# A change to a kernel

A Trainium2 kernel in Tile for eight cores. Each change is traced through the code before it is run; then its result is given, and at the end why.

## The inputs

From the reference program:

~~~python
kernel_name = 'mk_decoder_postln_d1_seqx_r8_68d850'
~~~

The reference program's inputs, by name, type and shape, before any split over the cores:

~~~text
x: bfloat16 [64, 64, 128]
ctx_768: bfloat16 [64, 64, 96]
L0_attn_g1: bfloat16 [128]
L0_attn_Wq: bfloat16 [1024, 128]
L0_attn_Wkv: bfloat16 [128, 128]
L0_attn_Wout: bfloat16 [128, 1024]
L0_attn_g2: bfloat16 [128]
L0_xattn_Wq: bfloat16 [128, 1024]
L0_xattn_Wk: bfloat16 [96, 1024]
L0_xattn_Wv: bfloat16 [96, 1024]
L0_xattn_Wo: bfloat16 [1024, 128]
L0_xattn_bo: bfloat16 [128]
L0_ffn_Wr: bfloat16 [8, 128]
L0_ffn_br: bfloat16 [8]
L0_ffn_Wl1: bfloat16 [8, 128, 512]
L0_ffn_bl1: bfloat16 [8, 512]
L0_ffn_Wl2: bfloat16 [8, 256, 128]
L0_ffn_bl2: bfloat16 [8, 128]
L0_ffn_biases_N: bfloat16 [8]
~~~

## The kernel

This version passes the check below. Parts that the changes do not touch are left out, as marked.

~~~python
import numpy as np
import ml_dtypes
from contextlib import ExitStack
from concourse import mybir, bass
from concourse.kernels.custom_comms.mesh import tile_mesh_allgather_device
BF = mybir.dt.bfloat16
FH = mybir.dt.float16
F32 = mybir.dt.float32
AF = mybir.ActivationFunctionType
OP = mybir.AluOpType
AX = mybir.AxisListType
ET = mybir.EngineType
ALL = ("core_a", "core_b", "hbm")
G = 4
HP = 8
MASK = -30000.0
SC2 = 2.0 ** 20
NBANK = 7
ACTX = (1, 3, 5)
RPRIO = 200
SPLITS = ((0, 256), (256, 256))
PE, ACT, DVE, POOL = "PE", "ACT", "DVE", "POOL"
C_ID, C_MQ, C_SE, C_PQ, C_SQ, CW = 0, 128, 192, 704, 960, 1984
def input_shard_spec():
    return {
        "x": (ALL, None, None),
        "ctx_768": (ALL, None, None),
        "L0_xattn_Wq": (None, ALL),
        "L0_xattn_Wk": (None, ALL),
        "L0_xattn_Wv": (None, ALL),
        "L0_xattn_Wo": (ALL, None),
    }
def _consts():
    c = np.zeros((128, CW), np.float32)
    p = np.arange(128)
    h2 = p // 64
    c[:, 0:128] = np.eye(128)
    i64 = p % 64
    c[:, C_MQ:C_MQ + 64] = np.where(np.arange(64)[None, :] > i64[:, None], MASK, 0.0)
    c[:, C_SE:C_SE + 512] = (p % 32)[:, None] == (np.arange(512) // 64)[None, :]
    for t in range(8):
        c[:, C_PQ + 32 * t:C_PQ + 32 * t + 32] = (np.arange(32)[None, :] % 16) == 2 * t + h2[:, None]
        c[:, C_SQ + 128 * t:C_SQ + 128 * t + 128] = SC2 ** 0.5 * ((p[:, None] % 16) == 2 * t + h2[None, :])
    return c.astype(np.float16)
def _consts_bf():
    c = np.zeros((128, 257), np.float32)
    p = np.arange(128)
    c[:, 0:128] = np.eye(128)
    c[:, 128:256] = (p[:, None] // 64) == (p[None, :] // 64)
    c[:, 256] = -1.0 * ((p % 32) >= 16)
    return c.astype(ml_dtypes.bfloat16)
class Bank:
    def __init__(self, name, dt=F32, cls=None):
        self.name, self.dt, self.cls, self.users, self.left, self.t = name, dt, cls, 0, 0, None
    def __getitem__(self, k):
        return self.t[k]
class Lazy:
    def __init__(self, mk):
        self.mk, self.t = mk, None
    def __getitem__(self, k):
        if self.t is None:
            self.t = self.mk()
        return self.t[k]
class Plan:
    HOP, SAME = 0.2, 0.12
    FILL = 0.8
    RES = 0.3
    QUOTA = dict(pm=4, bg=2, pq=3, ffn=5)
    def __init__(self):
        self.ops = []
        self.writers = {}
    def load(self, key, t):
        self.writers.setdefault(key, []).append(("t", t))
    def op(self, engs, fn, r=(), w=(), banks=(), prio=None, lat=0.0):
        if isinstance(engs, tuple):
            engs = [engs]
        deps, t0 = [], 0.0
        for k in r:
            assert k in self.writers, k
            for x in self.writers[k]:
                if isinstance(x, tuple):
                    t0 = max(t0, x[1])
                else:
                    deps.append(x)
        i = len(self.ops)
        for b in banks:
            b.users += 1
        self.ops.append(dict(engs=engs, fn=fn, deps=deps, t0=t0, banks=banks, prio=i if prio is None else prio, lat=lat,
                             name=w[0] if w else ""))
        for k in w:
            self.writers.setdefault(k, []).append(i)
        return i
    def chain(self, eng, steps, r=(), w=(), banks=(), prio=None):
        i = None
        for n, (cost, fn) in enumerate(steps):
            last = n == len(steps) - 1
            key = f"chain{len(self.ops)}"
            i = self.op((eng, cost), lambda e, fn=fn: fn(), r=r, w=w if last else [key], banks=banks, prio=prio)
            r = [key]
        return i
    def run(self, alloc, warm):
        ops = self.ops
        free = {PE: 0.0, ACT: 0.0, DVE: 0.0, POOL: 0.0}
        banks = [0.0] * NBANK
        for o in ops:
            for b in o["banks"]:
                b.left = b.users
        end, eng_of = {}, {}
        held = dict.fromkeys(self.QUOTA, 0)
        todo = set(range(len(ops)))
        order = []
        while todo:
            cand = []
            for i in todo:
                o = ops[i]
                if any(d not in end for d in o["deps"]):
                    continue
                new = [b for b in o["banks"] if b.left == b.users]
                if len(new) > len(banks) or any(b.cls and held[b.cls] >= self.QUOTA[b.cls] for b in new):
                    continue
                bt = sorted(banks)[len(new) - 1] + self.HOP if new else 0.0
                opts = []
                for e, c in o["engs"]:
                    s = max([free[e], o["t0"], bt] + [end[d] + ((0.0 if e == PE else self.SAME) if eng_of[d] == e else self.HOP) for d in o["deps"]])
                    opts.append((round(s + (c - o["engs"][0][1]), 2), e, c, s))
                k, e, c, s = min(opts)
                cand.append(((k, o["prio"], i), i, e, c, s, new))
            best = min(cand)[:] if cand else None
            if best is not None:
                _, i, e, c, s, new = best
                for x in sorted(cand, key=lambda x: x[0][1:]):
                    if x[2] == e and x[0][1] < best[0][1] and x[4] < s + self.RES * c:
                        best = x
                        break
            assert best is not None, "out of banks"
            _, i, e, c, s, new = best
            todo.remove(i)
            o = ops[i]
            o["start"], o["eng"], o["cost"] = s, e, c
            free[e] = s + c
            end[i] = s + c + o["lat"]
            eng_of[i] = e
            banks.sort()
            for b in new:
                banks.pop(0)
                if b.cls:
                    held[b.cls] += 1
            for b in o["banks"]:
                b.left -= 1
                if b.left == 0:
                    banks.append(end[i])
                    if b.cls:
                        held[b.cls] -= 1
            order.append((i, e, new, s))
        last = 1.0
        for i, e, new, s in order:
            if e == PE:
                warm(int((s - last) * (self.FILL if s < 20.0 else 0.0) / 0.27))
                last = s + dict(ops[i]["engs"])[PE]
            for b in new:
                b.t = alloc(b)
            ops[i]["fn"](e)
        return max(end.values())
def pe_t(*cols):
    return 0.04 + sum(max(c, 64) for c in cols) / 1900.0
def kernel(tc, ins, outs):
    nc = tc.nc
    out = outs[0]
    groups = [list(range(8))]
    V, S, T, P = nc.vector, nc.scalar, nc.tensor, nc.gpsimd
    ENG = {PE: T, ACT: S, DVE: V, POOL: P}
    with ExitStack() as es:
        es.enter_context(nc.allow_low_precision(reason="16-bit operands"))
        cp = es.enter_context(tc.sbuf_pool(name="const", bufs=1))
        pb = es.enter_context(tc.psum_pool(name="pbig", bufs=NBANK))
        wk = es.enter_context(tc.sbuf_pool(name="work", bufs=8))
        pw_ = es.enter_context(tc.psum_pool(name="pwarm", bufs=1))
        wtile = cp.tile([128, 512], BF, name="wtile")
        V.memset(wtile[:], 0.0)
        wbank = pw_.tile([128, 512], F32, name="wbank")
        def warm(k):
            for _ in range(k):
                T.matmul(wbank[:], lhsT=wtile[:, 0:128], rhs=wtile[:], start=True, stop=True)
        pl = Plan()
        def alloc(b):
            return pb.tile([128, 512 if b.dt == F32 else 1024], b.dt, tag="bank", name=b.name)
        def sb_(name, shape, dt):
            return cp.tile(shape, dt, name=name)
        S.preload_act_table_set("natural_log_exp_and_others")
        xs = sb_("xs", [128, G, 128], BF)
        for hf in range(2):
# ... lines 192 to 198 left out
        ch = sb_("ch", [128, CW], FH)
# ... lines 200 to 212 left out
        P.dma_start(out=xq[:], in_=ins["L0_xattn_Wq"][:, :])
        xkv = sb_("xkv", [96, 2, 128], BF)
        P.dma_start(out=xkv[:, 0, :], in_=ins["L0_xattn_Wk"][:, :])
        P.dma_start(out=xkv[:, 1, :], in_=ins["L0_xattn_Wv"][:, :])
        xo = sb_("xo", [128, 128], BF)
        P.dma_start(out=xo[:], in_=ins["L0_xattn_Wo"][:, :])
        nc.sync.dma_start(out=ch[:, 128:C_SQ], in_=cht[:, 128:C_SQ])
        nc.sync.dma_start(out=ch[:, C_SQ:CW], in_=cht[:, C_SQ:CW])
        maskq = ch[:, C_MQ:C_MQ + 64]
        ctx = sb_("ctx", [128, G, 96], BF)
        nc.sync.dma_start(out=ctx[:], in_=ins["ctx_768"].rearrange("b s d -> (b s) d").rearrange("(g p) d -> p g d", p=128))
        wo = sb_("wo", [128, 1024], BF)
        nc.sync.dma_start(out=wo[:], in_=ins["L0_attn_Wout"][:, :])
        g2b = sb_("g2b", [128, 128], BF)
        nc.sync.dma_start(out=g2b[:], in_=ins["L0_attn_g2"].rearrange("(a d) -> a d", a=1).to_broadcast([128, 128]))
        bnb = sb_("bnb", [128, 8], BF)
        nc.sync.dma_start(out=bnb[:], in_=ins["L0_ffn_biases_N"].rearrange("(a d) -> a d", a=1).to_broadcast([128, 8]))
        bor = sb_("bor", [1, 136], BF)
        nc.sync.dma_start(out=bor[:, 0:128], in_=ins["L0_xattn_bo"].rearrange("(a d) -> a d", a=1))
        nc.sync.dma_start(out=bor[:, 128:136], in_=ins["L0_ffn_br"].rearrange("(a d) -> a d", a=1))
        bl2 = sb_("bl2", [8, 128], BF)
        nc.sync.dma_start(out=bl2[:], in_=ins["L0_ffn_bl2"][:, :])
        w1 = sb_("w1", [128, 8, 512], BF)
        w1b = sb_("w1b", [128, 8, 512], BF)
        w1a = sb_("w1a", [128, 8, 512], FH)
        w2 = sb_("w2", [128, 8, 2, 128], BF)
        for key, t in dict(xs0=2.4, xs1=3.0, cb=2.7, idh=2.9, rows=4.6, wkv=3.0, wq0=3.8, wq1=4.4, xw=5.4, ch=5.0, csq=5.8, ctx=6.5, wo=7.3, vec=9.0,
                           w1=18.0, w2=21.0).items():
            pl.load(key, t)
        ones1 = sb_("ones1", [1, 128], BF)
        epst = sb_("epst", [128, 1], F32)
        half = sb_("half", [128, 4], F32)
        kbd = sb_("kbd", [128, 8, 2, 64], FH)
        vbd = sb_("vbd", [128, 8, 2, 64], FH)
        mineAB = sb_("mineAB", [128, 4, 128], FH)
        nm32 = sb_("nm32", [128, 16, 32], FH)
        P.memset(ones1[:], 1.0)
# ... lines 250 to 252 left out
        P.memset(half[:], -0.5)
        P.memset(mineAB[:], 0.0)
        P.memset(kbd[:], 0.0)
        P.memset(vbd[:], 0.0)
        P.memset(nm32[:], 0.0)
        pl.load("zero", 2.0)
        uid = [0]
        def tmp(shape, dt, nm="t"):
            uid[0] += 1
            return sb_(f"{nm}{uid[0]}", shape, dt)
        def rot(shape, dt, tag, bufs):
            return Lazy(lambda: wk.tile(shape, dt, tag=tag, name=tag, bufs=bufs))
        def copy(e, dst, src):
            if e == ACT:
                S.copy(dst, src)
            else:
                ENG[e].tensor_copy(dst, src)
        def rstd_op(var_fn, n, r, w):
            rs = tmp([128, n], F32, "rs")
            lv = tmp([128, n], F32, "lv")
            s1 = {ACT: lambda: S.activation(lv[:], var_fn(), AF.Ln, bias=epst[:]),
                  POOL: lambda: P.tensor_scalar(lv[:], var_fn(), 1e-5, None, OP.add)}
            s2 = {ACT: lambda: S.activation(rs[:], lv[:], AF.Exp, scale=-0.5),
                  POOL: lambda: P.tensor_tensor(rs[:], lv[:], half[:, 0:n], OP.pow)}
            return rs, lambda e, prio=None: pl.chain(e, [(0.19 if e == ACT else 0.18, s1[e]), (0.1 if e == ACT else 0.35 + 0.16 * n, s2[e])],
                                                     r=r, w=w, prio=prio)
        tab = []
        xn = sb_("xn", [128, G, 128], FH)
        mvs = sb_("mvs", [128, G, 2], F32)
# ... lines 282 to 304 left out
            def f(e):
                for j, g in enumerate(gs):
                    T.transpose(bk[:, 128 * j:128 * j + 128], xn[:, g, :], ident)
# ... lines 308 to 310 left out
        def prep_rows():
            bk = Bank("pr", BF)
            def f(e, bk=bk):
                T.transpose(bk[:, 0:41], rows[:], identb[0:41, 0:41])
            pl.op((PE, pe_t(64)), f, r=["rows", "cb"], w=["prows"], banks=[bk])
            def f(e, bk=bk):
                V.tensor_copy(colsf[:, 0:41], bk[:, 0:41])
                V.tensor_copy(wrT[:], bk[:, 33:41])
            pl.op((DVE, 0.25), f, r=["prows"], w=["colsf"], banks=[bk])
        def prep_weights():
            bk1 = Bank("pw", BF)
            def f(e):
                T.transpose(bk1[:, 128:256], wkv[:], identb)
            pl.op((PE, pe_t(128)), f, r=["wkv", "cb"], w=["pwkv"], banks=[bk1])
            def f(e):
                V.tensor_copy(wkvT[:, 0:2, :], bk1[:, 128:192].unsqueeze(1).to_broadcast([128, 2, 64]))
                V.tensor_copy(wkvT[:, 2, :], bk1[:, 192:256])
# ... lines 328 to 330 left out
                def f(e, bk2=bk2, k=k):
                    for t in range(4):
                        T.transpose(bk2[:, 128 * t:128 * t + 128], wq[:, 4 * k + t, :], identb)
# ... lines 334 to 353 left out
        def prep_v(hf):
            bs = slice(4 * hf, 4 * hf + 4)
            def f(e):
                for a in range(2):
                    P.tensor_copy(xnD[:, bs, a, :], xnT[:, 256 * hf:256 * hf + 256].rearrange("p (b j) -> p b j", b=4))
            pl.op((POOL, 0.6), f, r=[f"xnT{hf}"], w=[f"xnD{hf}"])
            bk = Bank("pv")
            def f(e):
                for b in range(4):
                    T.matmul(bk[:, 64 * b:64 * b + 64], lhsT=xnD[:, 4 * hf + b].rearrange("p a j -> p (a j)"), rhs=wkvT[:, 2, :], start=True, stop=True)
            pl.op((PE, pe_t(256)), f, r=[f"xnD{hf}", "wkvT"], w=[f"pv{hf}"], banks=[bk])
            for h in range(2):
                r = slice(64 * h, 64 * h + 64)
                pl.op([(ACT, 0.27), (DVE, 0.33)], lambda e, r=r, h=h: copy(e, vbd[r, bs, h, :], bk[r, 0:256].rearrange("p (b d) -> p b d", b=4)),
                      r=[f"pv{hf}", "zero"], w=[f"vbd{hf}"], banks=[bk])
        def prep_q(hf):
            hs = slice(256 * hf, 256 * hf + 256)
            q2s = []
            for u in range(4):
                bq = Bank("pq", cls="pq")
                q2 = rot([128, 2, 256], BF, "q2s", 5)
                def f(e, u=u, bq=bq):
                    for i in range(2):
                        T.matmul(bq[:, 256 * i:256 * i + 256], lhsT=wqT[:, 2 * u + i, :], rhs=xnT[:, hs], start=True, stop=True)
                pl.op((PE, pe_t(256, 256)), f, r=[f"wqT{u // 2}", f"xnT{hf}"], w=[f"pq{hf}{u}"], banks=[bq])
                qv = lambda u=u: q_sb[:, 2 * u:2 * u + 2, hs]
                pl.op([(ACT, 0.48), (DVE, 0.6)], lambda e, bq=bq, qv=qv: copy(e, qv(), bq[:].rearrange("p (t i) -> p t i", t=2)),
                      r=[f"pq{hf}{u}"], w=[f"q{hf}"], banks=[bq])
                pl.op([(DVE, 0.34), (POOL, 1.1)], lambda e, qv=qv, q2=q2: ENG[e].tensor_tensor(q2[:], qv(), qv(), OP.mult),
                      r=[f"q{hf}"], w=[f"qq{hf}"])
                q2s.append(q2)
            pnq = Bank("pnq")
            qn = sb_(f"qn{hf}", [128, 64], F32)
            rqh = sb_(f"rqh{hf}", [128, 64], BF)
            rq = sb_(f"rq{hf}", [128, 64], BF)
            def f(e):
                for t in range(HP):
                    for b in range(4):
                        T.matmul(pnq[32 * b:32 * b + 32, 0:64], lhsT=ch[:, C_PQ + 32 * t:C_PQ + 32 * t + 32],
                                 rhs=q2s[t // 2][:, t % 2, 64 * b:64 * b + 64], start=(t == 0), stop=(t == HP - 1), tile_position=(0, 32 * b))
            pl.op((PE, pe_t(512)), f, r=[f"qq{hf}", "ch"], w=[f"pnq{hf}"], banks=[pnq])
            pl.op((DVE, 0.13), lambda e: V.tensor_scalar(qn[:], pnq[:, 0:64], 1e-24, None, OP.max), r=[f"pnq{hf}"], w=[f"qm{hf}"], banks=[pnq])
            tab.append(pl.chain(ACT, [(0.14, lambda: S.activation(qn[:], qn[:], AF.Ln, scale=SC2)),
                                      (0.14, lambda: S.activation(qn[:], qn[:], AF.Exp, scale=-0.5))], r=[f"qm{hf}"], w=[f"qn{hf}"]))
            pl.chain(DVE, [(0.1, lambda: V.tensor_copy(rqh[:], qn[:])),
                           (0.2, lambda: V.scalar_tensor_tensor(rq[:], rqh[:], cneg[:], qn[:], OP.mult, OP.add))],
                     r=[f"qn{hf}", "cneg"], w=[f"rq{hf}"])
            pRs = [Bank("pRq") for b in range(4)]
            def f(e):
                for t in range(HP):
                    for b in range(4):
                        r = slice(32 * b, 32 * b + 32)
                        T.matmul(pRs[b][:, 64 * t:64 * t + 64], lhsT=ch[r, C_SQ + 128 * t:C_SQ + 128 * t + 128],
                                 rhs=rq[r, :], start=True, stop=True, tile_position=(32 * b, 0))
            pl.op((PE, pe_t(600)), f, r=[f"rq{hf}", "csq"], w=[f"pRq{hf}"], banks=pRs)
            for b in range(4):
                def f(e, b=b):
                    sl = (slice(None), slice(None), slice(256 * hf + 64 * b, 256 * hf + 64 * b + 64))
                    V.tensor_tensor(qh[sl], q_sb[sl], pRs[b][:].rearrange("p (t i) -> p t i", t=HP), OP.mult)
# ... lines 413 to 417 left out
        AB = sb_("AB", [128, 8, 512], FH)
        bk = Bank("pt", BF)
        def f(e, bk=bk):
            T.transpose(bk[:, 0:128], xq[:], identb)
            T.transpose(bk[:, 128:224], xkv[:, 0, :], identb[0:96, 0:96])
            T.transpose(bk[:, 256:352], xkv[:, 1, :], identb[0:96, 0:96])
        pl.op((PE, pe_t(128, 96, 96)), f, r=["xw", "cb"], w=["pt"], banks=[bk], prio=903)
        def f(e, bk=bk):
            copy(e, xT[:, 0, :], bk[:, 0:128])
            copy(e, xT[:, 1:3, 0:96], bk[:, 128:384].rearrange("p (a c) -> p a c", a=2)[:, :, 0:96])
        pl.op([(ACT, 0.45), (DVE, 0.35)], f, r=["pt"], w=["xT"], banks=[bk], prio=904)
        bks = [Bank("pab0"), Bank("pab1")]
        def f(e, bks=bks):
            for h in range(2):
                r = slice(64 * h, 64 * h + 64)
                T.matmul(bks[h][0:96, 0:128], lhsT=xT[r, 1, 0:96], rhs=xT[r, 0, :], start=True, stop=True)
                T.matmul(bks[h][0:96, 128:256], lhsT=xT[r, 2, 0:96], rhs=xo[r, :], start=True, stop=True)
        pl.op((PE, pe_t(512)), f, r=["xT", "xw"], w=["pab"], banks=bks, prio=905)
        def f(e, bks=bks):
            for h in range(2):
                V.tensor_scalar(mineAB[0:96, h, :], bks[h][0:96, 0:128], 0.125, None, OP.mult)
                V.tensor_copy(mineAB[0:96, 2 + h, :], bks[h][0:96, 128:256])
        pl.op((DVE, 0.85), f, r=["pab", "zero"], w=["mineAB"], banks=bks, prio=906)
        pl.op((POOL, 2.0), lambda e: tile_mesh_allgather_device(tc, AB[:], mineAB[:].rearrange("p a f -> p (a f)"), "R p f -> S p R f", replica_groups=groups),
              r=["mineAB"], w=["AB"], prio=907, lat=4.0)
        def f(e):
            P.memset(w1[:, 0, 0:1], 0.0)
            P.memset(w2[:, 0, 0, 0:1], 0.0)
            P.memset(w1b[96:128, :, :], 0.0)
            nc.sync.dma_start(out=w1[0:127, :, :], in_=ins["L0_ffn_Wl1"].rearrange("n d h -> d n h")[0:127])
            nc.sync.dma_start(out=w1[127:128, :, :], in_=ins["L0_ffn_bl1"].rearrange("(a n) h -> a n h", a=1))
            nc.sync.dma_start(out=w1b[0:127, :, :], in_=ins["L0_ffn_Wl1"].rearrange("n d h -> d n h")[127:128].to_broadcast([127, 8, 512]))
            nc.sync.dma_start(out=w2[:], in_=ins["L0_ffn_Wl2"].rearrange("n (c p) d -> p n c d", p=128))
        pl.op((POOL, 3.5), f, r=["mineAB"], prio=908)
        for x in range(8):
            pl.op((POOL, 1.0), lambda e, x=x: P.tensor_tensor(w1a[:, x, :], w1[:, x, :], w1b[:, x, :], OP.subtract), r=["w1"], w=[f"w1a{x}"],
                  prio=1600 + x)
        woT = sb_("woT", [128, HP, 128], BF)
        for k in range(2):
            bk = Bank("pwo", BF)
            def f(e, bk=bk, k=k):
                for t in range(4):
                    T.transpose(bk[:, 128 * t:128 * t + 128], wo[:, 512 * k + 128 * t:512 * k + 128 * t + 128], identb)
            pl.op((PE, pe_t(512)), f, r=["wo", "cb"], w=[f"pwo{k}"], banks=[bk], prio=1500)
            pl.op([(DVE, 0.35), (ACT, 0.5)], lambda e, bk=bk, k=k: copy(e, woT[:, 4 * k:4 * k + 4, :].rearrange("p t f -> p (t f)"), bk[:, 0:512]),
                  r=[f"pwo{k}"], w=["woT"], banks=[bk], prio=1500)
        ctxT = sb_("ctxT", [96, 512], BF)
        bk = Bank("pc", BF)
        def f(e, bk=bk):
            for g in range(G):
                T.transpose(bk[0:96, 128 * g:128 * g + 128], ctx[:, g, :], identb)
        pl.op((PE, pe_t(512)), f, r=["ctx", "cb"], w=["pc"], banks=[bk], prio=1400)
        pl.op([(DVE, 0.35), (ACT, 0.5)], lambda e, bk=bk: copy(e, ctxT[:], bk[0:96, 0:512]), r=["pc"], w=["ctxT"], banks=[bk], prio=1400)
        def softmax(nm, i, pm, front_r, front, front_c):
            u32 = tmp([128, 32], FH, "u")
            ex = rot([128, 512], FH, "ex", 6)
            pn = rot([128, 512], FH, "pn", 6)
            pT = rot([128, 512], FH, "pT", 6)
            s8 = tmp([128, 8], F32, "s8")
            r8 = tmp([128, 8], F32, "r8")
            pl.op((PE, front_c), front, r=front_r, w=[f"pm{nm}"], banks=[pm])
            pl.chain(DVE, [
                (0.6, lambda: V.tensor_reduce(nm32[:, i, 0:8], pm[:].rearrange("p (h j) -> p h j", h=8), AX.X, OP.max, negate=True)),
                (0.1, lambda: V.transpose(u32[:], nm32[:, i, :]))], r=[f"pm{nm}", "zero"], w=[f"u{nm}"], banks=[pm])
            def f(e):
                for g in range(4):
                    r = slice(32 * g, 32 * g + 32)
                    T.matmul(pm[r, :], lhsT=u32[r, :], rhs=ch[r, C_SE:C_SE + 512], start=False, stop=True, tile_position=(32 * g, 32 * g),
                             skip_group_check=True)
            pl.op((PE, pe_t(600)), f, r=[f"u{nm}", "ch"], w=[f"pn{nm}"], banks=[pm])
            tab.append(pl.op((ACT, 0.48), lambda e: S.activation(ex[:], pm[:], AF.Exp), r=[f"pn{nm}"], w=[f"ex{nm}"], banks=[pm]))
            hs = rot([128, 8, 32], F32, "hs", 4)
            ex2 = lambda: ex[:].rearrange("p (h a j) -> p h a j", h=8, a=2)
            pl.op((POOL, 0.52), lambda e: P.tensor_tensor(hs[:], ex2()[:, :, 0, :], ex2()[:, :, 1, :], OP.add), r=[f"ex{nm}"], w=[f"hs{nm}"])
            pl.chain(DVE, [(0.34, lambda: V.tensor_reduce(s8[:], hs[:], AX.X, OP.add)),
                           (0.12, lambda: V.reciprocal(r8[:], s8[:]))], r=[f"hs{nm}"], w=[f"r8{nm}"])
            def f(e):
                ENG[e].tensor_tensor(pn[:].rearrange("p (h j) -> p h j", h=8), ex[:].rearrange("p (h j) -> p h j", h=8),
                                     r8[:].unsqueeze(2).to_broadcast([128, 8, 64]), OP.mult)
            pl.op((POOL, 1.05), f, r=[f"r8{nm}", f"ex{nm}"], w=[f"pr{nm}"])
            bt = Bank("ptr", FH)
            def f(e):
                for t in range(4):
                    T.transpose(bt[:, 128 * t:128 * t + 128], pn[:, 128 * t:128 * t + 128], ident)
            pl.op((PE, pe_t(512)), f, r=[f"pr{nm}", "ch"], w=[f"ptr{nm}"], banks=[bt])
            pl.op([(DVE, 0.34), (ACT, 0.48)], lambda e: copy(e, pT[:], bt[:, 0:512]), r=[f"ptr{nm}"], w=[f"pT{nm}"], banks=[bt])
            return pT
        oT = [[None, None] for _ in range(G)]
        def self_unit(g, k):
            nm = f"s{g}{k}"
            pm = Bank("pm", cls="pm")
            def front(e):
                T.matmul(pm[:], lhsT=ident, rhs=maskq.unsqueeze(1).to_broadcast([128, 8, 64]), start=True, stop=False, skip_group_check=True)
                for t in range(4):
                    for b2 in range(2):
                        T.matmul(pm[64 * b2:64 * b2 + 64, 128 * t:128 * t + 128],
                                 lhsT=qh[:, 4 * k + t, 128 * g + 64 * b2:128 * g + 64 * b2 + 64],
                                 rhs=kbd[:, 2 * g + b2].rearrange("p h j -> p (h j)"), start=False, stop=True, skip_group_check=True)
            pT = softmax(nm, 2 * g + k, pm, [f"qh{g}", f"kbd{g // 2}", "ch"], front, pe_t(1024))
            po = Bank("po")
            def f(e):
                for b2 in range(2):
                    T.matmul(po[:].rearrange("p (t i) -> p t i", t=4)[:, :, 64 * b2:64 * b2 + 64],
                             lhsT=vbd[:, 2 * g + b2].rearrange("p h j -> p (h j)"),
                             rhs=pT[:].rearrange("p (t i) -> p t i", t=4)[:, :, 64 * b2:64 * b2 + 64], start=True, stop=True,
                             skip_group_check=True)
            pl.op((PE, pe_t(512)), f, r=[f"pT{nm}", f"vbd{g // 2}"], w=[f"po{nm}"], banks=[po])
            o_ = tmp([128, 512], FH, "oT")
            pl.op([(ACT, 0.48), (DVE, 0.6)], lambda e: copy(e, o_[:], po[:]), r=[f"po{nm}"], w=[f"o{g}{k}"], banks=[po])
            oT[g][k] = o_
        x1, x1T, x2 = [None] * G, [None] * G, [None] * G
        x2Ta = sb_("x2Ta", [128, 512], FH)
        x2To = sb_("x2To", [128, 512], FH)
        P.memset(x2To[96:128, :], 1.0)
        def stats(src):
            st = tmp([128, 6], F32, "st")
            mv = tmp([128, 2], F32, "mv")
            return mv, [(0.2, lambda: V.bn_stats(st[:], src())), (0.08, lambda: V.bn_aggr(mv[:], st[:]))]
        def ln_out(g, t2, key, nm, dstT, r2):
            mv, sf = r2
            rs, f = rstd_op(lambda: mv[:, 1:2], 1, [key], [f"rs{nm}{g}"])
            if nm == "x2":
                f(POOL)
            else:
                tab.append(f(ACT))
            o = tmp([128, 128], FH, nm)
            pl.op((DVE, 0.26), lambda e: V.tensor_scalar(o[:], t2[:], mv[:, 0:1], rs[:], OP.subtract, OP.mult),
# ... lines 545 to 554 left out
            def f(e):
                for t in range(HP):
                    T.matmul(py[:, 0:128], lhsT=oT[g][t // 4][:, 128 * (t % 4):128 * (t % 4) + 128], rhs=woT[:, t, :],
                             start=(t == 0), stop=(t == HP - 1))
# ... lines 559 to 572 left out
        Z = sb_("Z", [128, HP, 8, 2, 64], FH)
        VW = sb_("VW", [128, 8, HP, 128], FH)
        def z_prep(t, prio):
            for h in range(2):
                bz = Bank("pz", cls="bg")
                pl.op((PE, pe_t(512)), lambda e, bz=bz, h=h: T.matmul(bz[:], lhsT=AB[0:96, t, 128 * h:128 * h + 128], rhs=ctxT[:], start=True, stop=True),
                      r=["AB", "ctxT"], w=[f"pz{t}{h}"], banks=[bz], prio=prio)
                pl.op((ACT, 0.48), lambda e, bz=bz, h=h: copy(e, Z[:, t, :, h, :], bz[:].rearrange("p (b j) -> p b j", b=8)),
                      r=[f"pz{t}{h}"], w=[f"Z{t // 4}"], banks=[bz], prio=prio)
        def vw_prep(b, prio):
            for k in range(2):
                bz = Bank("pvw", cls="bg")
                def f(e, k=k, bz=bz):
                    for h in range(2):
                        T.matmul(bz[64 * h:64 * h + 64, :], lhsT=ctxT[:, 64 * b:64 * b + 64],
                                 rhs=AB[0:96, 4 * k:4 * k + 4, 256 + 128 * h:384 + 128 * h], start=True, stop=True)
                pl.op((PE, pe_t(512)), f, r=["AB", "ctxT"], w=[f"pvw{b}{k}"], banks=[bz], prio=prio)
                pl.op((ACT, 0.48), lambda e, bz=bz, k=k: copy(e, VW[:, b, 4 * k:4 * k + 4, :], bz[:].rearrange("p (t o) -> p t o", t=4)),
                      r=[f"pvw{b}{k}"], w=[f"VW{b // 2}"], banks=[bz], prio=prio)
        pN = [[None, None] for _ in range(G)]
        def cross_unit(g, k):
            nm = f"c{g}{k}"
            pm = Bank("pm", cls="pm")
            def front(e):
                for b2 in range(2):
                    T.matmul(pm[64 * b2:64 * b2 + 64, :], lhsT=x1T[g][:, 64 * b2:64 * b2 + 64],
                             rhs=Z[:, 4 * k:4 * k + 4, 2 * g + b2].rearrange("p t h j -> p t (h j)"), start=True, stop=True)
            pN[g][k] = softmax(nm, 8 + 2 * g + k, pm, [f"x1T{g}", f"Z{k}"], front, pe_t(512))
        def cross_out(g):
            py = Bank("py")
            def f(e):
                T.matmul(py[:, 0:128], lhsT=ones1[:], rhs=bor[:, 0:128], start=True, stop=False, skip_group_check=True)
                for t in range(HP):
                    for b2 in range(2):
                        T.matmul(py[64 * b2:64 * b2 + 64, 0:128],
                                 lhsT=pN[g][t // 4][:, 128 * (t % 4) + 64 * b2:128 * (t % 4) + 64 * b2 + 64],
                                 rhs=VW[:, 2 * g + b2, t, :], start=False, stop=(t == HP - 1), skip_group_check=True)
            pl.op((PE, pe_t(1024)), f, r=[f"pTc{g}0", f"pTc{g}1", f"VW{g}", "vec", "zero"], w=[f"pyc{g}"], banks=[py])
            t2 = tmp([128, 128], F32, "t2")
            r2 = stats(lambda: t2[:])
            pl.chain(DVE, [(0.2, lambda: V.tensor_tensor(t2[:], py[:, 0:128], x1[g][:], OP.add))] + r2[1],
                     r=[f"pyc{g}", f"x1{g}"], w=[f"t2c{g}"], banks=[py])
            x2[g] = ln_out(g, t2, f"t2c{g}", "x2", x2Ta[:, 128 * g:128 * g + 128], r2)
        for t in range(HP):
# ... lines 617 to 619 left out
        def self_group(g):
            for k in range(2):
                self_unit(g, k)
            self_out(g)
        def cross_group(g):
            for k in range(2):
                cross_unit(g, k)
            cross_out(g)
# ... lines 628 to 634 left out
        for si, (lo, n) in enumerate(SPLITS):
# ... lines 636 to 638 left out
            def f(e, bs=bs, gs=gs):
                for j, g in enumerate(gs):
                    T.matmul(bs[:, 8 * j:8 * j + 8], lhsT=x2Ta[:, 128 * g:128 * g + 128], rhs=wrT[:], start=True, stop=False, skip_group_check=True)
                    T.matmul(bs[:, 8 * j:8 * j + 8], lhsT=ones1[:], rhs=bor[:, 128:136], start=False, stop=True, skip_group_check=True)
# ... lines 643 to 661 left out
            def f(e, be=be, ew=ew, m=m):
                for j in range(m):
                    T.transpose(be[0:8, 128 * j:128 * j + 128], ew[:, j, :], ident)
# ... lines 665 to 669 left out
            for x0 in range(0, 8, per):
                bE = Bank("pE", FH)
                def f(e, bE=bE, x0=x0, per=per, ew=ew, m=m, n=n):
                    for i in range(per):
                        for j in range(m):
                            T.transpose(bE[:, n * i + 128 * j:n * i + 128 * j + 128], ew[:, j, x0 + i:x0 + i + 1].to_broadcast([128, 128]), ident)
                pl.op((PE, pe_t(per * n)), f, r=[f"ew{si}"], w=[f"pE{si}{x0}"], banks=[bE], prio=RPRIO)
                pl.op((DVE, 0.08 + per * n / 1920), lambda e, bE=bE, x0=x0, per=per, n=n, lo=lo, x2w=x2wA: V.tensor_tensor(
                    x2w[:, x0:x0 + per, lo:lo + n], x2To[:, lo:lo + n].unsqueeze(1).to_broadcast([128, per, n]),
                    bE[:, 0:per * n].rearrange("p (a b) -> p a b", a=per), OP.mult),
                    r=[f"pE{si}{x0}"] + [f"x2o{g}" for g in gs], w=[f"x2w{si}{x}" for x in range(x0, x0 + per)], banks=[bE], prio=RPRIO)
            for x in range(8):
                ba, bb = Bank("pa", cls="ffn"), Bank("pb", cls="ffn")
                sa = rot([128, 2, n], BF, "sa", 6)
                ge = rot([128, 2, n], BF, "ge", 6)
                def f(e, x=x, ba=ba, lo=lo, n=n):
                    for c in range(2):
                        T.matmul(ba[:, n * c:n * c + n], lhsT=w1a[:, x, 128 * c:128 * c + 128], rhs=x2To[:, lo:lo + n], start=True, stop=True, skip_group_check=True)
                pl.op((PE, pe_t(n, n)), f, r=[f"x2o{g}" for g in gs] + [f"w1a{x}"], w=[f"ha{si}{x}"], banks=[ba])
                pl.op((ACT, 0.06 + 2 * n / 1200), lambda e, ba=ba, sa=sa, n=n: S.activation(sa[:].rearrange("p c n -> p (c n)"), ba[:, 0:2 * n], AF.Silu),
                      r=[f"ha{si}{x}", "silu"], w=[f"sa{si}{x}"], banks=[ba])
                def f(e, x=x, bb=bb, lo=lo, n=n, x2w=x2wA):
                    for c in range(2):
                        T.matmul(bb[:, n * c:n * c + n], lhsT=w1a[:, x, 256 + 128 * c:384 + 128 * c], rhs=x2w[:, x, lo:lo + n], start=True, stop=True, skip_group_check=True)
                pl.op((PE, pe_t(n, n)), f, r=[f"x2w{si}{x}", f"w1a{x}"], w=[f"hb{si}{x}"], banks=[bb])
                if x in ACTX:
                    tb = rot([128, 2, n], BF, "tb", 4)
                    pl.op((ACT, 0.06 + 2 * n / 1200), lambda e, bb=bb, tb=tb, n=n: S.copy(tb[:].rearrange("p c n -> p (c n)"), bb[:, 0:2 * n]),
                          r=[f"hb{si}{x}"], w=[f"tb{si}{x}"], banks=[bb])
                    pl.op([(DVE, 0.07 + n / 960), (POOL, 0.1 + n / 260)], lambda e, tb=tb, sa=sa, ge=ge: ENG[e].tensor_tensor(ge[:], tb[:], sa[:], OP.mult),
                          r=[f"tb{si}{x}", f"sa{si}{x}"], w=[f"ge{si}{x}"])
                else:
                    pl.op((DVE, 0.07 + 2 * n / 960), lambda e, bb=bb, sa=sa, ge=ge, n=n: V.tensor_tensor(
                        ge[:].rearrange("p c n -> p (c n)"), bb[:, 0:2 * n], sa[:].rearrange("p c n -> p (c n)"), OP.mult),
                        r=[f"hb{si}{x}", f"sa{si}{x}"], w=[f"ge{si}{x}"], banks=[bb])
                gts.append(ge)
            py = Bank("pyf")
            def f(e, py=py, m=m, lo=lo, n=n, ewT=ewT):
                T.matmul(py[:, 0:n], lhsT=ones1[:], rhs=zrow[:, 0:n], start=True, stop=False, skip_group_check=True)
                for j in range(m):
                    T.matmul(py[:, 128 * j:128 * j + 128], lhsT=ewT[:, j:n:m], rhs=bl2[:], start=False, stop=False, skip_group_check=True)
                    T.matmul(py[:, 128 * j:128 * j + 128], lhsT=x2Ta[:, lo + j:lo + n:m], rhs=ident, start=False, stop=False, skip_group_check=True)
            pl.op((PE, pe_t(2 * n)), f, r=[f"ewT{si}"] + [f"x2T{g}" for g in gs] + ["vec"], w=[f"pyf{si}"], banks=[py])
            prev = f"pyf{si}"
            for x in range(8):
                def f(e, py=py, x=x, m=m, n=n, ge=gts[x]):
                    for j in range(m):
                        for c in range(2):
                            T.matmul(py[:, 128 * j:128 * j + 128], lhsT=ge[:, c, j:n:m], rhs=w2[:, x, c, :], start=False,
                                     stop=(x == 7 and c == 1), skip_group_check=True)
                pl.op((PE, pe_t(2 * n)), f, r=[f"ge{si}{x}", "w2", prev], w=[f"pyf{si}{x}"], banks=[py])
                prev = f"pyf{si}{x}"
            mine = tmp([128, m, 128], BF, "mine")
            mv = tmp([128, m, 2], F32, "mvf")
            for j in range(m):
                st = tmp([128, 6], F32, "st")
                pl.chain(DVE, [(0.2, lambda st=st, py=py, j=j: V.bn_stats(st[:], py[:, 128 * j:128 * j + 128])),
                               (0.08, lambda st=st, mv=mv, j=j: V.bn_aggr(mv[:, j, :], st[:]))], r=[prev], w=[f"mvf{si}"], banks=[py])
            rs, f = rstd_op(lambda mv=mv: mv[:, :, 1], m, [f"mvf{si}"], [f"rsf{si}"])
            f(POOL)
            for j in range(m):
                pl.op((DVE, 0.32), lambda e, j=j, py=py, mv=mv, rs=rs, mine=mine: V.tensor_scalar(
                    mine[:, j, :], py[:, 128 * j:128 * j + 128], mv[:, j, 0:1], rs[:, j:j + 1], OP.subtract, OP.mult),
                    r=[f"rsf{si}"], w=[f"mine{si}"], banks=[py])
            ev = sb_(f"every{si}", [128, 8, n], BF)
            def f(e, si=si, ev=ev, mine=mine, lo=lo, n=n, m=m):
                tile_mesh_allgather_device(tc, ev[:], mine[:].rearrange("p g f -> p (g f)"), "R p f -> S p R f", replica_groups=groups)
                of = out.rearrange("b s d -> (b s) d").rearrange("(r k) d -> r k d", r=8)[:, lo:lo + n, :].rearrange("r (p m) d -> p r m d", m=m)
                nc.sync.dma_start(out=of, in_=ev[:].rearrange("p r (m d) -> p r m d", m=m))
            pl.op((POOL, 2.0), f, r=[f"mine{si}"], w=[f"out{si}"])
        with tc.manual_schedule(engines={ET.PE, ET.Activation, ET.DVE, ET.Pool}):
# ... lines 741 to 743 left out
~~~

## The check

Each version is built for the chip and then run in the instruction-level simulator with its race detector on. The run must end, and the outputs must be finite and agree with the reference within bounds. A version can fail by a data race, a semaphore race, a deadlock, NaN or inf, wrong values, a read of memory that it has not written, or a refusal by the build. The simulator fills memory that was never written with NaN and refuses most reads of bytes that still belong to an earlier tile. Tile gives a tile its slot at its first write; tiles of one tag take their slots in the order in which the code first writes them, while other ready work may be reordered; a deadlock over slots is found when the kernel is built. The race detector takes semaphore waits and drains, with what follows from them, as order. Queue order serves between TensorE's matmuls and transposes, except in the row-tile case below; on another engine it does not order a compute instruction's write after an earlier compute instruction's read, whatever the distance. It also counts as data races, when nothing orders them, two engines on one PSUM bank and 32-partition quadrant, reads included; two matmuls from different row tiles of one tiling mode into one bank and quadrant; and two Pool instructions in which different Q7 cores both read or both write the same 16 partitions, the cores being counted from each operand's start partition. A wait on an engine's compute instruction covers its earlier compute instructions. Most reads of SBUF or PSUM bytes last written under another tensor's name are refused, padding included.

## Change 1, to the kernel above

~~~diff
--- before.py
+++ after.py
@@ -50,13 +50,15 @@
     c[:, 256] = -1.0 * ((p % 32) >= 16)
     return c.astype(ml_dtypes.bfloat16)
 class Bank:
+    psum = True
     def __init__(self, name, dt=F32, cls=None):
         self.name, self.dt, self.cls, self.users, self.left, self.t = name, dt, cls, 0, 0, None
     def __getitem__(self, k):
         return self.t[k]
 class Lazy:
-    def __init__(self, mk):
-        self.mk, self.t = mk, None
+    psum = False
+    def __init__(self, mk, cls):
+        self.mk, self.t, self.cls, self.users, self.left = mk, None, cls, 0, 0
     def __getitem__(self, k):
         if self.t is None:
             self.t = self.mk()
@@ -65,7 +67,7 @@
     HOP, SAME = 0.2, 0.12
     FILL = 0.8
     RES = 0.3
-    QUOTA = dict(pm=4, bg=2, pq=3, ffn=5)
+    QUOTA = dict(pm=4, bg=2, pq=3, ffn=5, ex=6, pn=6, pT=6, hs=4, q2s=5, sa=6, ge=6, tb=4)
     def __init__(self):
         self.ops = []
         self.writers = {}
@@ -116,9 +118,10 @@
                 if any(d not in end for d in o["deps"]):
                     continue
                 new = [b for b in o["banks"] if b.left == b.users]
-                if len(new) > len(banks) or any(b.cls and held[b.cls] >= self.QUOTA[b.cls] for b in new):
+                np_ = sum(b.psum for b in new)
+                if np_ > len(banks) or any(b.cls and held[b.cls] >= self.QUOTA[b.cls] for b in new):
                     continue
-                bt = sorted(banks)[len(new) - 1] + self.HOP if new else 0.0
+                bt = sorted(banks)[np_ - 1] + self.HOP if np_ else 0.0
                 opts = []
                 for e, c in o["engs"]:
                     s = max([free[e], o["t0"], bt] + [end[d] + ((0.0 if e == PE else self.SAME) if eng_of[d] == e else self.HOP) for d in o["deps"]])
@@ -142,13 +145,15 @@
             eng_of[i] = e
             banks.sort()
             for b in new:
-                banks.pop(0)
+                if b.psum:
+                    banks.pop(0)
                 if b.cls:
                     held[b.cls] += 1
             for b in o["banks"]:
                 b.left -= 1
                 if b.left == 0:
-                    banks.append(end[i])
+                    if b.psum:
+                        banks.append(end[i])
                     if b.cls:
                         held[b.cls] -= 1
             order.append((i, e, new, s))
@@ -158,7 +163,8 @@
                 warm(int((s - last) * (self.FILL if s < 20.0 else 0.0) / 0.27))
                 last = s + dict(ops[i]["engs"])[PE]
             for b in new:
-                b.t = alloc(b)
+                if b.psum:
+                    b.t = alloc(b)
             ops[i]["fn"](e)
         return max(end.values())
 def pe_t(*cols):
@@ -232,12 +238,13 @@
         nc.sync.dma_start(out=bor[:, 128:136], in_=ins["L0_ffn_br"].rearrange("(a d) -> a d", a=1))
         bl2 = sb_("bl2", [8, 128], BF)
         nc.sync.dma_start(out=bl2[:], in_=ins["L0_ffn_bl2"][:, :])
+        zt = nc.inline_tensor(np.zeros((1, 4096), ml_dtypes.bfloat16), name="zt")
         w1 = sb_("w1", [128, 8, 512], BF)
         w1b = sb_("w1b", [128, 8, 512], BF)
         w1a = sb_("w1a", [128, 8, 512], FH)
         w2 = sb_("w2", [128, 8, 2, 128], BF)
         for key, t in dict(xs0=2.4, xs1=3.0, cb=2.7, idh=2.9, rows=4.6, wkv=3.0, wq0=3.8, wq1=4.4, xw=5.4, ch=5.0, csq=5.8, ctx=6.5, wo=7.3, vec=9.0,
-                           w1=18.0, w2=21.0).items():
+                           w1=26.0, w2=29.0).items():
             pl.load(key, t)
         ones1 = sb_("ones1", [1, 128], BF)
         epst = sb_("epst", [128, 1], F32)
@@ -261,7 +268,7 @@
             uid[0] += 1
             return sb_(f"{nm}{uid[0]}", shape, dt)
         def rot(shape, dt, tag, bufs):
-            return Lazy(lambda: wk.tile(shape, dt, tag=tag, name=tag, bufs=bufs))
+            return Lazy(lambda: wk.tile(shape, dt, tag=tag, name=tag, bufs=bufs), tag if tag in pl.QUOTA else None)
         def copy(e, dst, src):
             if e == ACT:
                 S.copy(dst, src)
@@ -380,7 +387,7 @@
                 pl.op([(ACT, 0.48), (DVE, 0.6)], lambda e, bq=bq, qv=qv: copy(e, qv(), bq[:].rearrange("p (t i) -> p t i", t=2)),
                       r=[f"pq{hf}{u}"], w=[f"q{hf}"], banks=[bq])
                 pl.op([(DVE, 0.34), (POOL, 1.1)], lambda e, qv=qv, q2=q2: ENG[e].tensor_tensor(q2[:], qv(), qv(), OP.mult),
-                      r=[f"q{hf}"], w=[f"qq{hf}"])
+                      r=[f"q{hf}"], w=[f"qq{hf}"], banks=[q2])
                 q2s.append(q2)
             pnq = Bank("pnq")
             qn = sb_(f"qn{hf}", [128, 64], F32)
@@ -391,7 +398,7 @@
                     for b in range(4):
                         T.matmul(pnq[32 * b:32 * b + 32, 0:64], lhsT=ch[:, C_PQ + 32 * t:C_PQ + 32 * t + 32],
                                  rhs=q2s[t // 2][:, t % 2, 64 * b:64 * b + 64], start=(t == 0), stop=(t == HP - 1), tile_position=(0, 32 * b))
-            pl.op((PE, pe_t(512)), f, r=[f"qq{hf}", "ch"], w=[f"pnq{hf}"], banks=[pnq])
+            pl.op((PE, pe_t(512)), f, r=[f"qq{hf}", "ch"], w=[f"pnq{hf}"], banks=[pnq] + q2s)
             pl.op((DVE, 0.13), lambda e: V.tensor_scalar(qn[:], pnq[:, 0:64], 1e-24, None, OP.max), r=[f"pnq{hf}"], w=[f"qm{hf}"], banks=[pnq])
             tab.append(pl.chain(ACT, [(0.14, lambda: S.activation(qn[:], qn[:], AF.Ln, scale=SC2)),
                                       (0.14, lambda: S.activation(qn[:], qn[:], AF.Exp, scale=-0.5))], r=[f"qm{hf}"], w=[f"qn{hf}"]))
@@ -443,12 +450,13 @@
         def f(e):
             P.memset(w1[:, 0, 0:1], 0.0)
             P.memset(w2[:, 0, 0, 0:1], 0.0)
-            P.memset(w1b[96:128, :, :], 0.0)
+            P.memset(w1b[:, 0, 0:1], 0.0)
+            nc.sync.dma_start(out=w1b[127:128, :, :], in_=zt[:, :].rearrange("a (n h) -> a n h", n=8))
             nc.sync.dma_start(out=w1[0:127, :, :], in_=ins["L0_ffn_Wl1"].rearrange("n d h -> d n h")[0:127])
             nc.sync.dma_start(out=w1[127:128, :, :], in_=ins["L0_ffn_bl1"].rearrange("(a n) h -> a n h", a=1))
             nc.sync.dma_start(out=w1b[0:127, :, :], in_=ins["L0_ffn_Wl1"].rearrange("n d h -> d n h")[127:128].to_broadcast([127, 8, 512]))
             nc.sync.dma_start(out=w2[:], in_=ins["L0_ffn_Wl2"].rearrange("n (c p) d -> p n c d", p=128))
-        pl.op((POOL, 3.5), f, r=["mineAB"], prio=908)
+        pl.op((POOL, 0.1), f, r=["mineAB"], prio=908)
         for x in range(8):
             pl.op((POOL, 1.0), lambda e, x=x: P.tensor_tensor(w1a[:, x, :], w1[:, x, :], w1b[:, x, :], OP.subtract), r=["w1"], w=[f"w1a{x}"],
                   prio=1600 + x)
@@ -485,22 +493,22 @@
                     T.matmul(pm[r, :], lhsT=u32[r, :], rhs=ch[r, C_SE:C_SE + 512], start=False, stop=True, tile_position=(32 * g, 32 * g),
                              skip_group_check=True)
             pl.op((PE, pe_t(600)), f, r=[f"u{nm}", "ch"], w=[f"pn{nm}"], banks=[pm])
-            tab.append(pl.op((ACT, 0.48), lambda e: S.activation(ex[:], pm[:], AF.Exp), r=[f"pn{nm}"], w=[f"ex{nm}"], banks=[pm]))
+            tab.append(pl.op((ACT, 0.48), lambda e: S.activation(ex[:], pm[:], AF.Exp), r=[f"pn{nm}"], w=[f"ex{nm}"], banks=[pm, ex]))
             hs = rot([128, 8, 32], F32, "hs", 4)
             ex2 = lambda: ex[:].rearrange("p (h a j) -> p h a j", h=8, a=2)
-            pl.op((POOL, 0.52), lambda e: P.tensor_tensor(hs[:], ex2()[:, :, 0, :], ex2()[:, :, 1, :], OP.add), r=[f"ex{nm}"], w=[f"hs{nm}"])
+            pl.op((POOL, 0.52), lambda e: P.tensor_tensor(hs[:], ex2()[:, :, 0, :], ex2()[:, :, 1, :], OP.add), r=[f"ex{nm}"], w=[f"hs{nm}"], banks=[ex, hs])
             pl.chain(DVE, [(0.34, lambda: V.tensor_reduce(s8[:], hs[:], AX.X, OP.add)),
-                           (0.12, lambda: V.reciprocal(r8[:], s8[:]))], r=[f"hs{nm}"], w=[f"r8{nm}"])
+                           (0.12, lambda: V.reciprocal(r8[:], s8[:]))], r=[f"hs{nm}"], w=[f"r8{nm}"], banks=[hs])
             def f(e):
                 ENG[e].tensor_tensor(pn[:].rearrange("p (h j) -> p h j", h=8), ex[:].rearrange("p (h j) -> p h j", h=8),
                                      r8[:].unsqueeze(2).to_broadcast([128, 8, 64]), OP.mult)
-            pl.op((POOL, 1.05), f, r=[f"r8{nm}", f"ex{nm}"], w=[f"pr{nm}"])
+            pl.op((POOL, 1.05), f, r=[f"r8{nm}", f"ex{nm}"], w=[f"pr{nm}"], banks=[ex, pn])
             bt = Bank("ptr", FH)
             def f(e):
                 for t in range(4):
                     T.transpose(bt[:, 128 * t:128 * t + 128], pn[:, 128 * t:128 * t + 128], ident)
-            pl.op((PE, pe_t(512)), f, r=[f"pr{nm}", "ch"], w=[f"ptr{nm}"], banks=[bt])
-            pl.op([(DVE, 0.34), (ACT, 0.48)], lambda e: copy(e, pT[:], bt[:, 0:512]), r=[f"ptr{nm}"], w=[f"pT{nm}"], banks=[bt])
+            pl.op((PE, pe_t(512)), f, r=[f"pr{nm}", "ch"], w=[f"ptr{nm}"], banks=[bt, pn])
+            pl.op([(DVE, 0.34), (ACT, 0.48)], lambda e: copy(e, pT[:], bt[:, 0:512]), r=[f"ptr{nm}"], w=[f"pT{nm}"], banks=[bt, pT])
             return pT
         oT = [[None, None] for _ in range(G)]
         def self_unit(g, k):
@@ -521,7 +529,7 @@
                              lhsT=vbd[:, 2 * g + b2].rearrange("p h j -> p (h j)"),
                              rhs=pT[:].rearrange("p (t i) -> p t i", t=4)[:, :, 64 * b2:64 * b2 + 64], start=True, stop=True,
                              skip_group_check=True)
-            pl.op((PE, pe_t(512)), f, r=[f"pT{nm}", f"vbd{g // 2}"], w=[f"po{nm}"], banks=[po])
+            pl.op((PE, pe_t(512)), f, r=[f"pT{nm}", f"vbd{g // 2}"], w=[f"po{nm}"], banks=[po, pT])
             o_ = tmp([128, 512], FH, "oT")
             pl.op([(ACT, 0.48), (DVE, 0.6)], lambda e: copy(e, o_[:], po[:]), r=[f"po{nm}"], w=[f"o{g}{k}"], banks=[po])
             oT[g][k] = o_
@@ -607,7 +615,7 @@
                         T.matmul(py[64 * b2:64 * b2 + 64, 0:128],
                                  lhsT=pN[g][t // 4][:, 128 * (t % 4) + 64 * b2:128 * (t % 4) + 64 * b2 + 64],
                                  rhs=VW[:, 2 * g + b2, t, :], start=False, stop=(t == HP - 1), skip_group_check=True)
-            pl.op((PE, pe_t(1024)), f, r=[f"pTc{g}0", f"pTc{g}1", f"VW{g}", "vec", "zero"], w=[f"pyc{g}"], banks=[py])
+            pl.op((PE, pe_t(1024)), f, r=[f"pTc{g}0", f"pTc{g}1", f"VW{g}", "vec", "zero"], w=[f"pyc{g}"], banks=[py] + pN[g])
             t2 = tmp([128, 128], F32, "t2")
             r2 = stats(lambda: t2[:])
             pl.chain(DVE, [(0.2, lambda: V.tensor_tensor(t2[:], py[:, 0:128], x1[g][:], OP.add))] + r2[1],
@@ -687,7 +695,7 @@
                         T.matmul(ba[:, n * c:n * c + n], lhsT=w1a[:, x, 128 * c:128 * c + 128], rhs=x2To[:, lo:lo + n], start=True, stop=True, skip_group_check=True)
                 pl.op((PE, pe_t(n, n)), f, r=[f"x2o{g}" for g in gs] + [f"w1a{x}"], w=[f"ha{si}{x}"], banks=[ba])
                 pl.op((ACT, 0.06 + 2 * n / 1200), lambda e, ba=ba, sa=sa, n=n: S.activation(sa[:].rearrange("p c n -> p (c n)"), ba[:, 0:2 * n], AF.Silu),
-                      r=[f"ha{si}{x}", "silu"], w=[f"sa{si}{x}"], banks=[ba])
+                      r=[f"ha{si}{x}", "silu"], w=[f"sa{si}{x}"], banks=[ba, sa])
                 def f(e, x=x, bb=bb, lo=lo, n=n, x2w=x2wA):
                     for c in range(2):
                         T.matmul(bb[:, n * c:n * c + n], lhsT=w1a[:, x, 256 + 128 * c:384 + 128 * c], rhs=x2w[:, x, lo:lo + n], start=True, stop=True, skip_group_check=True)
@@ -695,13 +703,13 @@
                 if x in ACTX:
                     tb = rot([128, 2, n], BF, "tb", 4)
                     pl.op((ACT, 0.06 + 2 * n / 1200), lambda e, bb=bb, tb=tb, n=n: S.copy(tb[:].rearrange("p c n -> p (c n)"), bb[:, 0:2 * n]),
-                          r=[f"hb{si}{x}"], w=[f"tb{si}{x}"], banks=[bb])
+                          r=[f"hb{si}{x}"], w=[f"tb{si}{x}"], banks=[bb, tb])
                     pl.op([(DVE, 0.07 + n / 960), (POOL, 0.1 + n / 260)], lambda e, tb=tb, sa=sa, ge=ge: ENG[e].tensor_tensor(ge[:], tb[:], sa[:], OP.mult),
-                          r=[f"tb{si}{x}", f"sa{si}{x}"], w=[f"ge{si}{x}"])
+                          r=[f"tb{si}{x}", f"sa{si}{x}"], w=[f"ge{si}{x}"], banks=[tb, sa, ge])
                 else:
                     pl.op((DVE, 0.07 + 2 * n / 960), lambda e, bb=bb, sa=sa, ge=ge, n=n: V.tensor_tensor(
                         ge[:].rearrange("p c n -> p (c n)"), bb[:, 0:2 * n], sa[:].rearrange("p c n -> p (c n)"), OP.mult),
-                        r=[f"hb{si}{x}", f"sa{si}{x}"], w=[f"ge{si}{x}"], banks=[bb])
+                        r=[f"hb{si}{x}", f"sa{si}{x}"], w=[f"ge{si}{x}"], banks=[bb, sa, ge])
                 gts.append(ge)
             py = Bank("pyf")
             def f(e, py=py, m=m, lo=lo, n=n, ewT=ewT):
@@ -717,7 +725,7 @@
                         for c in range(2):
                             T.matmul(py[:, 128 * j:128 * j + 128], lhsT=ge[:, c, j:n:m], rhs=w2[:, x, c, :], start=False,
                                      stop=(x == 7 and c == 1), skip_group_check=True)
-                pl.op((PE, pe_t(2 * n)), f, r=[f"ge{si}{x}", "w2", prev], w=[f"pyf{si}{x}"], banks=[py])
+                pl.op((PE, pe_t(2 * n)), f, r=[f"ge{si}{x}", "w2", prev], w=[f"pyf{si}{x}"], banks=[py, gts[x]])
                 prev = f"pyf{si}{x}"
             mine = tmp([128, m, 128], BF, "mine")
             mv = tmp([128, m, 2], F32, "mvf")
~~~

### Trace

**Step 1. Hunks in order.**
- `Bank` gains `psum = True`. `Lazy` gains `psum = False`, `cls`, `users` and `left`.
- `QUOTA` gains ex, pn, pT (6 each), hs 4, q2s 5, sa 6, ge 6, tb 4.
- `run` counts only PSUM objects in `np_`, in the free bank list and in `alloc`.
- A new DRAM constant `zt` [1, 4096] bf16 is added. Planned times of w1 and w2 go from 18/21 to 26/29.
- `rot` passes its tag as `cls` if the tag is in `QUOTA`, else None.
- `q2`, `ex`, `hs`, `pn`, `pT`, `sa`, `tb` and `ge` join the `banks` lists of their writers and readers.
- The `w1b` memset of partitions 96..127 becomes a one-column memset plus a DMA of zeros into partition 127. The op's planned cost falls from 3.5 to 0.1.

**Step 2. Do the new objects behave in `op` and `run`?** `op` does `b.users += 1`, and `Lazy` now starts `users` at 0. `run` sets `b.left = b.users` for every object in `o["banks"]`. For `ex` the users are the exp, the hs add and the pn multiply, so 3. At the exp, `left == users` makes it new and held["ex"] rises by one. It falls after the pn multiply. For `hs` the users are the Pool add and both DVE chain steps, 3, since `chain` passes `banks` to each step. For `pn` they are multiply and transpose. For `pT` they are the copy and either `po` or `cross_out`. `q2` has its writer and the pnq matmul, `tb` its copy and multiply, `sa` Silu and multiply, `ge` its writer and the pyf matmul. No printed reader of these tiles lacks an entry.

**Step 3. Is the PSUM accounting still right?** For exp, `banks=[pm, ex]` gives new = [ex] and `np_` = 0, so `bt` = 0.0 and no index of −1 is taken. For pnq, `banks=[pnq] + q2s` gives new = [pnq] and `np_` = 1, so one bank is popped. `if b.psum: b.t = alloc(b)` keeps a `Lazy` from getting a PSUM tile; its own `__getitem__` makes the tile at first use. `Lazy` has no `name` or `dt`, and only `alloc` would ask for them. At the last use of a `Lazy`, nothing is appended to the bank list. The list stays at seven entries.

**Step 4. Do the list expressions exist when evaluated?** `[pnq] + q2s` is evaluated after four appends. `[py] + pN[g]` is evaluated in `cross_out`, after both `cross_unit` calls of that g have stored a `Lazy`. `gts[x]` was already taken as a default argument in the same trip. `pl` exists before `rot` is called. Any direct `Lazy(...)` in left-out lines cannot be judged; the printed maker is `rot` alone.

**Step 5. Can a slot deadlock arise in the emitted order?** Quota equals `bufs` for each tag: q2s 5, ex 6, pn 6, pT 6, hs 4, sa 6, tb 4, ge 6. A seventh `ex` becomes a candidate only after one earlier `ex` has had its last user appended to `order`. Emission follows `order`, so a tile's first write comes after the accesses that free some slot. Slots may be freed out of acquisition order, and the tile allocator hands them out from a free pool, so that suffices. For these tags this closes on the test `held[b.cls] >= self.QUOTA[b.cls]`.

**Step 6. Can the planner itself stick at "out of banks"?** The tight case is q2s: each half needs four at once and five exist. A 3+2 split between halves would leave no candidate. That same split in the old order would have stuck on the five slots. The early decisions precede the changed Pool op, which needs `mineAB` (from xw at 5.4), so only a late part of half 1 could shift. The new quota refuses no order that holds at most five `q2s` tiles at every point of the emission order. Half 0 has the lower indices, so ties go to it. The risk stays small but is not closed by a line.

**Step 7. The FFN tags.** `pyf{si}{x}` frees `ge` in order x = 0..7. Blocking needs six later ones taken before the next one due. The w1a ops run in order by prio 1600+x and start no sooner than 26, so ha0, ha1, ... become ready in turn. At x = 0, `ge` is written by DVE, then pyf00 frees it once pyf0 has issued. At x = 3, tb must be copied on ACT first, a delay of about 0.5, while DVE makes about one other `ge`. At x = 7 the hold is at most a few. The time w2=29 delays starts but does not remove a candidate, so held `ge` tiles wait in plan time and then drain. For `sa`, six held by split 1 would need all its x2w to lag; split 0's x2w come earlier. PSUM: ffn at most 5 leaves two for pyf and bE.

**Step 8. pT, with cross units.** Six `pT` held by cross units cover at least two whole groups of the four, so some `cross_out` is ready as soon as VW is, and VW needs only bg banks and AB. A full `pT` keeps `bt` waiting in a bank. Three such `bt` together with four `pm` would be needed to fill the seven; draining `po` has lower indices than later fronts. No stuck state is found.

**Step 9. Who writes each byte of w1b?** `P.memset(w1b[:, 0, 0:1], 0.0)` writes one element on every partition. The zt DMA writes [127:128, 8, 512], 4096 elements, and `zt` rearranged is [1, 8, 512]: shapes match. The broadcast DMA writes partitions 0..126. So all 128 × 4096 elements are written before `w1a` reads them. The two DMAs touch disjoint partitions, so their lack of mutual order is harmless. Both overlap the memset, and Tile records that write-after-write and makes the SP queue wait. Row 127 of w1a is then bias minus zero, as before.

**Step 10. Legality.** The zeros go DRAM to SBUF in bf16 with no cast, so the SP queue is legal: the Trainium skill's DMA page ties only cast and accumulate to GpSimd. One partition means few engines but also few descriptors, far below 65,535. The memset starts at partition 0, so each Q7 core stays on its own 16 partitions, where the removed one began at 96. Whether `inline_tensor` is already called in this form lies in left-out lines. SBUF does not grow.

**Step 11. Could a changed order read w1 before its load?** `w1a` has only the time key w1, now 26, while the load op depends on `mineAB` and starts much earlier. The smallest start is picked first, so the load precedes. The later time widens that margin. PSUM hazards after reordering remain covered by data dependences and bank slots; each `pm` row tile writes its own quadrant.

**Step 12. Weighing.** No certain fault was found. The remaining possibility is a planner stall from quotas, which ends the build. The riskiest new access is the zero row of `w1b`, closed by the zt DMA over `w1b[127:128, :, :]` together with the broadcast over 0..126. The forecast is a pass.

Verdict before the run: it passes the check (chance of passing: 82 in 100).

### Result

The version passed the check.

## Why change 1 passed

A near version deadlocked:

~~~text
concourse.bass_interp.DeadlockException: Deadlock detected!
Tile sa_1569 (needed by I-1570, InstActivation from kernel.py::691) is waiting for a slot of tag 'sa' (without tag= or offset=, a tile's tag is its name) of pool 'work' (bufs=6); all of that tag's slots are held by sa_1484, sa_1504, sa_1517, sa_1531, sa_1535, sa_1549.
Tile pb_1612 (needed by I-1613, InstMatmult from kernel.py::695) is waiting for a slot of tag 'bank' of pool 'pbig' (bufs=7); all of that tag's slots are held by pa_1557, pb_1566, pb_1597, pb_1601, pb_1605, pt_1573, py_1575.
If the tiles on a line above must be live at the same time, raise bufs= for their tag or give some of them another tag.
[cut]
~~~

From that version to this one (the hunks that bear on the fault; 9 others are left out):

~~~diff
--- before.py
+++ after.py
@@ -56,6 +57,7 @@
         return self.t[k]
 class Lazy:
-    def __init__(self, mk):
-        self.mk, self.t = mk, None
+    psum = False
+    def __init__(self, mk, cls):
+        self.mk, self.t, self.cls, self.users, self.left = mk, None, cls, 0, 0
     def __getitem__(self, k):
         if self.t is None:
@@ -66,5 +68,5 @@
     FILL = 0.8
     RES = 0.3
-    QUOTA = dict(pm=4, bg=2, pq=3, ffn=5)
+    QUOTA = dict(pm=4, bg=2, pq=3, ffn=5, ex=6, pn=6, pT=6, hs=4, q2s=5, sa=6, ge=6, tb=4)
     def __init__(self):
         self.ops = []
@@ -117,7 +119,8 @@
                     continue
                 new = [b for b in o["banks"] if b.left == b.users]
-                if len(new) > len(banks) or any(b.cls and held[b.cls] >= self.QUOTA[b.cls] for b in new):
+                np_ = sum(b.psum for b in new)
+                if np_ > len(banks) or any(b.cls and held[b.cls] >= self.QUOTA[b.cls] for b in new):
                     continue
-                bt = sorted(banks)[len(new) - 1] + self.HOP if new else 0.0
+                bt = sorted(banks)[np_ - 1] + self.HOP if np_ else 0.0
                 opts = []
                 for e, c in o["engs"]:
@@ -263,5 +269,5 @@
             return sb_(f"{nm}{uid[0]}", shape, dt)
         def rot(shape, dt, tag, bufs):
-            return Lazy(lambda: wk.tile(shape, dt, tag=tag, name=tag, bufs=bufs))
+            return Lazy(lambda: wk.tile(shape, dt, tag=tag, name=tag, bufs=bufs), tag if tag in pl.QUOTA else None)
         def copy(e, dst, src):
             if e == ACT:
@@ -690,5 +696,5 @@
                 pl.op((PE, pe_t(n, n)), f, r=[f"x2o{g}" for g in gs] + [f"w1a{x}"], w=[f"ha{si}{x}"], banks=[ba])
                 pl.op((ACT, 0.06 + 2 * n / 1200), lambda e, ba=ba, sa=sa, n=n: S.activation(sa[:].rearrange("p c n -> p (c n)"), ba[:, 0:2 * n], AF.Silu),
-                      r=[f"ha{si}{x}", "silu"], w=[f"sa{si}{x}"], banks=[ba])
+                      r=[f"ha{si}{x}", "silu"], w=[f"sa{si}{x}"], banks=[ba, sa])
                 def f(e, x=x, bb=bb, lo=lo, n=n, x2w=x2wA):
                     for c in range(2):
@@ -698,11 +704,11 @@
                     tb = rot([128, 2, n], BF, "tb", 4)
                     pl.op((ACT, 0.06 + 2 * n / 1200), lambda e, bb=bb, tb=tb, n=n: S.copy(tb[:].rearrange("p c n -> p (c n)"), bb[:, 0:2 * n]),
-                          r=[f"hb{si}{x}"], w=[f"tb{si}{x}"], banks=[bb])
+                          r=[f"hb{si}{x}"], w=[f"tb{si}{x}"], banks=[bb, tb])
                     pl.op([(DVE, 0.07 + n / 960), (POOL, 0.1 + n / 260)], lambda e, tb=tb, sa=sa, ge=ge: ENG[e].tensor_tensor(ge[:], tb[:], sa[:], OP.mult),
-                          r=[f"tb{si}{x}", f"sa{si}{x}"], w=[f"ge{si}{x}"])
+                          r=[f"tb{si}{x}", f"sa{si}{x}"], w=[f"ge{si}{x}"], banks=[tb, sa, ge])
                 else:
                     pl.op((DVE, 0.07 + 2 * n / 960), lambda e, bb=bb, sa=sa, ge=ge, n=n: V.tensor_tensor(
                         ge[:].rearrange("p c n -> p (c n)"), bb[:, 0:2 * n], sa[:].rearrange("p c n -> p (c n)"), OP.mult),
-                        r=[f"hb{si}{x}", f"sa{si}{x}"], w=[f"ge{si}{x}"], banks=[bb])
+                        r=[f"hb{si}{x}", f"sa{si}{x}"], w=[f"ge{si}{x}"], banks=[bb, sa, ge])
                 gts.append(ge)
             py = Bank("pyf")
@@ -720,5 +726,5 @@
                             T.matmul(py[:, 128 * j:128 * j + 128], lhsT=ge[:, c, j:n:m], rhs=w2[:, x, c, :], start=False,
                                      stop=(x == 7 and c == 1), skip_group_check=True)
-                pl.op((PE, pe_t(2 * n)), f, r=[f"ge{si}{x}", "w2", prev], w=[f"pyf{si}{x}"], banks=[py])
+                pl.op((PE, pe_t(2 * n)), f, r=[f"ge{si}{x}", "w2", prev], w=[f"pyf{si}{x}"], banks=[py, gts[x]])
                 prev = f"pyf{si}{x}"
             mine = tmp([128, m, 128], BF, "mine")
~~~

The weak place is the emission order of tiles that rotate through a few SBUF slots. In the near version only PSUM banks were counted. The planner could therefore emit a `Silu` that first writes a seventh `sa` before the multiply that frees an earlier one.

Its message shows this. `sa_1569`, needed by the activation, waits while six `sa` tiles hold all six slots. `pb_1612` waits while seven tiles hold all the banks. One of those is `pa_1557`, likely the input of the waiting `Silu`. The rest of the cycle is cut off.

The rule comes from the code and the message: a tile's first write is safe from this fault when it is emitted after the accesses that free a slot; emitted before them, it can close a cycle of waits. This version gives `Lazy` a class and users, and puts `sa`, `tb` and `ge` into `banks` at their writers and readers. A candidate is refused by `held[b.cls] >= self.QUOTA[b.cls]`, with `sa=6, ge=6, tb=4` equal to `bufs`. `np_` keeps these tiles out of the bank count.

The passing kernel lacked this count as well. Its planned times `w1=18.0, w2=21.0` and the old load cost likely gave an order that happened to fit. The near version already had 26.0 and 29.0.

On a chip. No chip run of this version is shown, and a pass in the simulator leaves that open.

The trace in hindsight. Step 5 decided it, and its line is the real one.

- Step 3, "The list stays at seven entries": the free list shrinks by pops. Free plus held banks make seven.
- Step 8, "Three such `bt` together with four `pm` would be needed": `pm=4`, `bg=2` and one `bt` also make seven. The same step's "VW needs only bg banks and AB" leaves out `ctxT`, which `vw_prep` also reads.
- Step 11, "The smallest start is picked first": `x[4] < s + self.RES * c` lets a later start with a lower prio win. Here that favours the load at 908 over 1600.

Step 7's "about one other `ge`" and "at most a few" were guesses. Step 12 called the zero row of `w1b` the riskiest new access; the near version has that row too, and the fault its message reports lies elsewhere. The result settles the planner-stall doubt of steps 6 to 8 and the `inline_tensor` doubt of step 10.

To carry over. When planned times or costs change in a kernel whose own planner fixes the emission order, check that every rotating tag, SBUF as well as PSUM, is counted against its `bufs`, from the first write to the last reader, or that its dependences alone put each first write after the accesses that free a slot.
